# Tail of the second layer: a second pair of split left-hand tiles for tile NT-2, main products taken in halves, and reordered low-rank updates

A Trainium2 kernel in raw Bass, reviewed for correctness before it was run.

## The reference

~~~python
import numpy as np
import jax
import jax.numpy as jnp
def _softmax(x, axis=-1):
    return jax.nn.softmax(x, axis=axis)
def _gelu(x):
    return jax.nn.gelu(x, approximate=True)
def _silu(x):
    return jax.nn.silu(x)
def _sigmoid(x):
    return jax.nn.sigmoid(x)
def _layernorm(x, axis=-1, eps=1e-05):
    m = jnp.mean(x, axis=axis, keepdims=True)
    v = jnp.var(x, axis=axis, keepdims=True)
    return (x - m) / jnp.sqrt(v + eps)
def _scatter_add(tgt, idx, src, axis=0):
    return tgt.at[idx].add(src)
def _segment_sum(src, seg, n):
    return jax.ops.segment_sum(src, seg, n)
kernel_name = 'mk_adaln_ffn_d2_seqx_r4_fe49bf'
def setup_inputs(seed: int=0):
    np.random.seed(seed)
    _w = jnp.asarray
    def _rec_inputs():
        import jax
        import jax.numpy as jnp
        _rk = jax.random.key(seed)
        x = -0.000125 + 0.9999 * jax.random.normal(jax.random.fold_in(_rk, 1), (32, 64, 1024), jnp.float32)
        _lenS = 64 - jax.random.randint(jax.random.fold_in(_rk, 7), (32,), 0, max(1, 64 // 4) + 1, jnp.int32)
        _lenS2 = 64 - jax.random.randint(jax.random.fold_in(_rk, 8), (32,), 0, max(1, 64 // 4) + 1, jnp.int32)
        cond_128 = 0.0061147 + 1.02565 * jax.random.normal(jax.random.fold_in(_rk, 11), (32, 128), jnp.float32)
        fside_S_0 = -0.022604 + 0.987366 * jax.random.normal(jax.random.fold_in(_rk, 12), (64,), jnp.float32)
        return (x, cond_128, fside_S_0)
    x, cond_128, fside_S_0 = _rec_inputs()
    def _L0_cond_setup():
        import jax, jax.numpy as jnp
        import numpy as np
        K = 8
        T = 1.0
        D_EMBD = 128
        IN_C = 64
        OUT_C = 64
        BS = 32
        H = 1024
        HID = 128
        key = jax.random.key(seed)
        ks = jax.random.split(key, 10)
        s = lambda fan_in: 1.0 / np.sqrt(fan_in)
        return {'x': jax.random.normal(ks[0], (BS, IN_C, H), dtype=jnp.float32), 'embedding': jax.random.normal(ks[1], (BS, D_EMBD), dtype=jnp.float32), 'W0': jax.random.normal(ks[2], (D_EMBD, HID), dtype=jnp.float32) * s(D_EMBD), 'b0': jnp.zeros((HID,), dtype=jnp.float32), 'W1': jax.random.normal(ks[3], (HID, HID), dtype=jnp.float32) * s(HID), 'b1': jnp.zeros((HID,), dtype=jnp.float32), 'W2': jax.random.normal(ks[4], (HID, K), dtype=jnp.float32) * s(HID), 'b2': jnp.zeros((K,), dtype=jnp.float32), 'weight': jax.random.normal(ks[5], (K, OUT_C, IN_C, 1), dtype=jnp.float32) * s(IN_C), 'bias_k': jax.random.normal(ks[6], (K, OUT_C), dtype=jnp.float32) * 0.1}
    _L0_cond_all = _L0_cond_setup()
    _L0_cond_in = {k: v for k, v in _L0_cond_all.items() if k in ('W0', 'b0', 'W1', 'b1', 'W2', 'b2', 'weight', 'bias_k')}
    del _L0_cond_all
    def _L0_ffn_setup():
        import jax, jax.numpy as jnp
        import numpy as np
        TOP_K = 2
        key = jax.random.key(seed)
        k1, k2, k3 = jax.random.split(key, 3)
        B, S, H, O, E = (2048, 1, 1024, 1024, 8)
        x = jax.random.normal(k1, (B, S, H), dtype=jnp.float32)
        gate_w = jax.random.normal(k2, (H, E), dtype=jnp.float32) * 0.02
        expert_w = jax.random.normal(k3, (E, H, O), dtype=jnp.float32) * 0.02
        return {'x': x, 'gate_w': gate_w, 'expert_w': expert_w}
    _L0_ffn_all = _L0_ffn_setup()
    _L0_ffn_in = {k: v for k, v in _L0_ffn_all.items() if k in ('gate_w', 'expert_w')}
    del _L0_ffn_all
    def _L1_cond_setup():
        import jax, jax.numpy as jnp
        import numpy as np
        from jax import lax
        N, C_IN, L = (32, 64, 1024)
        C_OUT, K, GROUPS = (64, 9, 4)
        C_DIM, PAD, STRIDE = (128, 4, 1)
        key = jax.random.key(seed)
        k1, k2, k3, k4, k5 = jax.random.split(key, 5)
        x = jax.random.normal(k1, (N, C_IN, L), dtype=jnp.float32)
        c = jax.random.normal(k2, (N, C_DIM), dtype=jnp.float32)
        weight = jax.random.normal(k3, (C_OUT, C_IN // GROUPS, K), dtype=jnp.float32)
        c_weight = jax.random.normal(k4, (C_OUT, C_DIM), dtype=jnp.float32)
        bias = jax.random.normal(k5, (C_OUT,), dtype=jnp.float32)
        return {'x': x, 'c': c, 'weight': weight, 'c_weight': c_weight, 'bias': bias}
    _L1_cond_all = _L1_cond_setup()
    _L1_cond_in = {k: v for k, v in _L1_cond_all.items() if k in ('weight', 'c_weight')}
    del _L1_cond_all
    def _L1_ffn_setup():
        import jax, jax.numpy as jnp
        import numpy as np
        B, S, IN, OUT = (4, 512, 1024, 1024)
        E, K, R = (8, 2, 16)
        CAP_FACTOR = 3.0
        ALPHA = 1.0 / R
        LN_EPS = 1e-05
        key = jax.random.key(seed)
        ks = jax.random.split(key, 6)
        return {'x': jax.random.normal(ks[0], (B, S, IN), dtype=jnp.float32), 'weight': jax.random.normal(ks[1], (OUT, IN), dtype=jnp.float32) * 0.02, 'lora_A': jax.random.normal(ks[2], (E, IN, R), dtype=jnp.float32) / np.sqrt(R), 'lora_B': jax.random.normal(ks[3], (E, R, OUT), dtype=jnp.float32) * 0.02, 'gw1': jax.random.normal(ks[4], (4 * E, IN), dtype=jnp.float32) * 0.02, 'gb1': jnp.zeros((4 * E,), dtype=jnp.float32), 'ln_gamma': jnp.ones((4 * E,), dtype=jnp.float32), 'ln_beta': jnp.zeros((4 * E,), dtype=jnp.float32), 'gw2': jax.random.normal(ks[5], (E, 4 * E), dtype=jnp.float32) * 0.02, 'gb2': jnp.zeros((E,), dtype=jnp.float32)}
    _L1_ffn_all = _L1_ffn_setup()
    _L1_ffn_in = {k: v for k, v in _L1_ffn_all.items() if k in ('weight', 'lora_A', 'lora_B', 'gw1', 'gb1', 'ln_gamma', 'ln_beta', 'gw2', 'gb2')}
    del _L1_ffn_all
    return {'x': x, 'cond_128': cond_128, 'fside_S_0': fside_S_0, 'L0_cond_W0': _L0_cond_in['W0'], 'L0_cond_b0': _L0_cond_in['b0'], 'L0_cond_W1': _L0_cond_in['W1'], 'L0_cond_b1': _L0_cond_in['b1'], 'L0_cond_W2': _L0_cond_in['W2'], 'L0_cond_b2': _L0_cond_in['b2'], 'L0_cond_weight': _L0_cond_in['weight'], 'L0_cond_bias_k': _L0_cond_in['bias_k'], 'L0_ffn_gate_w': _L0_ffn_in['gate_w'], 'L0_ffn_expert_w': _L0_ffn_in['expert_w'], 'L1_cond_weight': _L1_cond_in['weight'], 'L1_cond_c_weight': _L1_cond_in['c_weight'], 'L1_ffn_weight': _L1_ffn_in['weight'], 'L1_ffn_lora_A': _L1_ffn_in['lora_A'], 'L1_ffn_lora_B': _L1_ffn_in['lora_B'], 'L1_ffn_gw1': _L1_ffn_in['gw1'], 'L1_ffn_gb1': _L1_ffn_in['gb1'], 'L1_ffn_ln_gamma': _L1_ffn_in['ln_gamma'], 'L1_ffn_ln_beta': _L1_ffn_in['ln_beta'], 'L1_ffn_gw2': _L1_ffn_in['gw2'], 'L1_ffn_gb2': _L1_ffn_in['gb2']}
def reference(x, cond_128, fside_S_0, L0_cond_W0, L0_cond_b0, L0_cond_W1, L0_cond_b1, L0_cond_W2, L0_cond_b2, L0_cond_weight, L0_cond_bias_k, L0_ffn_gate_w, L0_ffn_expert_w, L1_cond_weight, L1_cond_c_weight, L1_ffn_weight, L1_ffn_lora_A, L1_ffn_lora_B, L1_ffn_gw1, L1_ffn_gb1, L1_ffn_ln_gamma, L1_ffn_ln_beta, L1_ffn_gw2, L1_ffn_gb2):
    import jax
    import jax.numpy as jnp
    def _L0_cond_ref(x, embedding, W0, b0, W1, b1, W2, b2, weight, bias_k):
        import jax, jax.numpy as jnp
        import numpy as np
        K = 8
        T = 1.0
        D_EMBD = 128
        IN_C = 64
        OUT_C = 64
        BS = 32
        H = 1024
        HID = 128
        h = jax.nn.gelu(embedding @ W0 + b0, approximate=False)
        h = jax.nn.gelu(h @ W1 + b1, approximate=False)
        att = jax.nn.softmax((h @ W2 + b2) / T, axis=-1)
        agg_w = jnp.einsum('bk,koi->boi', att, weight[..., 0])
        agg_b = att @ bias_k
        out = jnp.einsum('boi,bih->boh', agg_w, x) + agg_b[:, :, None]
        return out
    def _L0_ffn_ref(x, gate_w, expert_w):
        import jax, jax.numpy as jnp
        import numpy as np
        TOP_K = 2
        E = gate_w.shape[-1]
        logits = jnp.einsum('bsh,he->bse', x, gate_w)
        topv, topi = jax.lax.top_k(logits, TOP_K)
        w = jax.nn.softmax(topv, axis=-1)
        onehot = jax.nn.one_hot(topi, E, dtype=x.dtype)
        w_e = jnp.einsum('bske,bsk->bse', onehot, w)
        out = jnp.einsum('bsh,eho,bse->bso', x, expert_w, w_e)
        return out
    def _L1_cond_ref(x, c, weight, c_weight, bias):
        import jax, jax.numpy as jnp
        import numpy as np
        from jax import lax
        N, C_IN, L = (32, 64, 1024)
        C_OUT, K, GROUPS = (64, 9, 4)
        C_DIM, PAD, STRIDE = (128, 4, 1)
        out = lax.conv_general_dilated(x, weight, window_strides=(STRIDE,), padding=[(PAD, PAD)], dimension_numbers=('NCH', 'OIH', 'NCH'), feature_group_count=GROUPS)
        ctx = jnp.einsum('nd,od->no', c, c_weight)
        out = out + ctx[:, :, None] + bias[None, :, None]
        return out
    def _L1_ffn_ref(x, weight, lora_A, lora_B, gw1, gb1, ln_gamma, ln_beta, gw2, gb2):
        import jax, jax.numpy as jnp
        import numpy as np
        B, S, IN, OUT = (4, 512, 1024, 1024)
        E, K, R = (8, 2, 16)
        CAP_FACTOR = 3.0
        ALPHA = 1.0 / R
        LN_EPS = 1e-05
        orig_shape = x.shape
        xf = x.reshape(-1, orig_shape[-1])
        N = xf.shape[0]
        capacity = int(CAP_FACTOR * N / E)
        h = xf @ gw1.T + gb1
        mu = jnp.mean(h, axis=-1, keepdims=True)
        var = jnp.mean((h - mu) ** 2, axis=-1, keepdims=True)
        h = (h - mu) * jax.lax.rsqrt(var + LN_EPS) * ln_gamma + ln_beta
        h = jax.nn.relu(h)
        gates = h @ gw2.T + gb2
        top_v, top_i = jax.lax.top_k(gates, K)
        top_g = jax.nn.softmax(top_v, axis=-1)
        onehot = (top_i[..., None] == jnp.arange(E)).astype(xf.dtype)
        counts = onehot.sum(axis=0)
        allowed = (counts <= capacity).astype(xf.dtype)
        w = jnp.einsum('nke,nk,ke->ne', onehot, top_g, allowed)
        main = xf @ weight.T
        tmp = jnp.einsum('ni,eir->enr', xf, lora_A)
        tmp = tmp * w.T[:, :, None]
        lora = jnp.einsum('enr,ero->no', tmp, lora_B) * ALPHA
        out = main + lora
        return out.reshape(*orig_shape[:-1], weight.shape[0])
    x = x + _L0_ffn_ref(_L0_cond_ref(x, cond_128, L0_cond_W0, L0_cond_b0, L0_cond_W1, L0_cond_b1, L0_cond_W2, L0_cond_b2, L0_cond_weight, L0_cond_bias_k), L0_ffn_gate_w, L0_ffn_expert_w)
    x = x + _L1_ffn_ref(_L1_cond_ref(x, cond_128, L1_cond_weight, L1_cond_c_weight, fside_S_0), L1_ffn_weight, L1_ffn_lora_A, L1_ffn_lora_B, L1_ffn_gw1, L1_ffn_gb1, L1_ffn_ln_gamma, L1_ffn_ln_beta, L1_ffn_gw2, L1_ffn_gb2)
    return x
_drawn_inputs = setup_inputs
def setup_inputs(seed=0):
    import zlib
    import numpy as np
    out = dict(_drawn_inputs(seed))
    spreads = {'L0_cond_b0': (0.0, 0.353),
     'L0_cond_b1': (0.0, 0.1),
     'L0_cond_b2': (0.0, 0.1),
     'L1_ffn_gb1': (0.0, 0.8),
     'L1_ffn_ln_gamma': (1.0, 0.6),
     'L1_ffn_ln_beta': (0.0, 0.647),
     'L1_ffn_gb2': (0.0, 0.1)}
    factors = {'L1_ffn_gw1': 2.678}
    for name, (base, spread) in spreads.items():
        noise = np.random.default_rng([zlib.crc32(name.encode()), seed]).standard_normal(out[name].shape)
        drawn = base * np.exp(spread * noise) if base else spread * noise
        out[name] = jnp.asarray(drawn.astype(out[name].dtype))
    for name, factor in factors.items():
        out[name] = (out[name] * factor).astype(out[name].dtype)
    return out
~~~

## The kernel before

This version passed the check below.

Parts that the change does not touch are left out, as marked.

~~~python
from contextlib import ExitStack
import numpy as np
import concourse.bass as bass
from concourse import mybir
ALU = mybir.AluOpType
ACT = mybir.ActivationFunctionType
AX = mybir.AxisListType
F32 = mybir.dt.float32
F32R = mybir.dt.float32r
I32 = mybir.dt.int32
U32 = mybir.dt.uint32
P = 128
B, CH, H = 32, 64, 1024
N = B * CH
NT = N // P
E = 8
K8 = 8
SLOTS = 2 * NT + E - 1
HC = H // P
HALF = H // 2
R = 16
HG = 4 * E
TAPS, PAD = 9, 4
PH = 8
CP = P // PH
CQ = CH // CP
WINS = (TAPS - 1 + PH - 1) // PH + 1
MW = (H + 2 * PAD) // PH
MC = H // PH // P
CAPACITY = int(3.0 * N / E)
ALPHA = 1.0 / R
TQ = NT * P // HALF
TG = NT // TQ
LN_EPS = 1e-5
QUAD = 4
QP = P // QUAD
SPARE = 640
EARLY_UPS = 11
LOADED = [2, 3, 4, 5, 6, 7]
G_AT, L_AT, R_AT = 0, 2 * E, 4 * E
QO = CH // QUAD
CREDIT, DMA_CREDIT = 1, 16
G1W = E * R + HG
def columns(widths):
    at, out = 0, {}
    for name, w in widths:
        out[name] = (at, at + w)
        at += w
    return out, at
CA, CA_W = columns([("emb", B), ("w0", P), ("w1", P), ("w2", K8), ("b0", 1), ("b1", 1), ("b2", K8), ("ident", P),
                    ("gate", HC * E), ("kbias", K8), ("half", 2), ("tri", P), ("ones", P), ("iota", P),
                    ("thr", NT - 1), ("cw", CH), ("fside", CH), ("tok", NT), ("pick", E)])
CB, CB_W = columns([("gb1", HG), ("gamma", HG), ("beta", HG), ("gb2", E), ("gw2", E * HG)])
class Chain:
    def __init__(self, eng, sem, base=0):
        self.eng, self.sem, self.base, self.n = eng, sem, base, 0
    def add(self, ins):
        ins.then_inc(self.sem, 1)
        self.n += 1
        return self.n
    def wait(self, n=None):
        self.eng.wait_ge(self.sem, self.base + (self.n if n is None else n))
    def link(self, ins):
        self.add(ins)
        self.wait()
ROW_OF = np.arange(P).reshape(2 * CQ, CP).T.reshape(-1)
def build(nc, x, x_t, kern, x_ph, consts_a, consts_b, expert_w, conv_w, down_w, lora_b, out):
    ctx = ExitStack()
    with ctx:
        def sb(name, shape, dt=F32):
            return ctx.enter_context(nc.sbuf_tensor(name, shape, dt))
        def sem(name):
            return ctx.enter_context(nc.semaphore(name))
        def dram(name, shape, dt=F32):
            return nc.dram_tensor(name, shape, dt, kind="Internal").ap()
# ... lines 76 to 78 left out
        bank = [ctx.enter_context(nc.psum_tensor(f"bank{i}", [P, 512], F32)) for i in range(8)]
# ... lines 80 to 83 left out
        def c(name, rows=P):
            a, b = CA[name]
            return ca[0:rows, a:b]
        def d(name):
            a, b = CB[name]
            return cb[:, a:b]
        with nc.sbuf_tensor("weights_1", [P, 2, HC, H], F32R) as weights_1:
            pass
        res = sb("res", [P, NT, H])
        weights = [sb("weights_0", [P, 2, HC, H], F32R), weights_1]
        w_hi = [w[:, 0] for w in weights]
        w_lo = [w[:, 1] for w in weights]
        with nc.sbuf_tensor("l_hi", [P, HC, P], F32R) as l_hi:
            with nc.sbuf_tensor("l_lo", [P, HC, P], F32R) as l_lo:
                pass
        bd = sb("bd", [P, NT, P])
        with nc.sbuf_tensor("lead", [P, 6 * H], F32):
            with nc.sbuf_tensor("twt_lo", [P, TQ, HALF], F32R) as twt_lo:
                pass
        work = sb("work", [P, 8 * H])
        def row(i, n=1):
            return work[:, i * H:(i + n) * H]
        x_sb = [res[:, t, :] for t in range(NT)]
        xt_pair = [row(2 * p, 2).rearrange("p (j k m) -> p k j m", j=2, k=HC) for p in range(2)]
        c0_sb = [row(4), row(5)]
        kern_sb = row(4, 2).rearrange("p (o i) -> p o i", o=QO)
        oh_lo = row(7)[:, 0:4 * P].rearrange("p (m n) -> p m n", m=4)
        oh_hi = row(7)[:, 4 * P:8 * P].rearrange("p (m n) -> p m n", m=4)
        raw = [row(i) for i in range(4)]
        yo = row(5)
        xg = row(4)
# ... lines 115 to 120 left out
        with nc.sbuf_tensor("twt_hi", [P, TQ, HALF], F32R) as twt_hi:
            pass
        x1p = [sb(f"x1p_{j}", [P, 2, CQ, MW]) for j in range(2)]
        raw0 = [row(6), x1p[0][:, :, :, :].rearrange("p b u w -> p (b u w)")[:, 0:H]]
        with nc.sbuf_tensor("up_hi", [P, 2, HALF], F32R) as up_hi:
            with nc.sbuf_tensor("up_lo", [P, 2, HALF], F32R) as up_lo:
                pass
        ctxb = sb("ctxb", [P, B, CH])
        early = ctxb[:, :, :].rearrange("p n o -> p (n o)")
# ... lines 130 to 136 left out
        with nc.sbuf_tensor("first_out", [P, H], F32) as first_out:
            pass
        h0 = sb("h0", [P, B])
        h1 = sb("h1", [P, B])
# ... lines 141 to 280 left out
        s_c1 = sem("s_c1")
        s_ch = sem("s_ch")
        s_cl = sem("s_cl")
        s_g1 = sem("s_g1")
        s_g1e = sem("s_g1e")
        s_ve = sem("s_ve")
        s_sd = sem("s_sd")
        s_m0 = sem("s_m0")
        s_m1 = sem("s_m1")
        s_me0 = sem("s_me0")
        s_me1 = sem("s_me1")
# ... lines 292 to 307 left out
        def slots(eng, body, pairs=E // 2):
            with eng.Fori(0, pairs) as pair:
                for odd in range(2):
                    e = pair * 2 + odd
# ... lines 312 to 314 left out
                    body(first, e, odd, True)
                    with eng.Fori(second, end) as g:
                        body(g, e, odd, False)
        def turned(it):
            return it - sum(n < it for n in LOADED)
        def block(g, b):
            rows = slice(b * CH, (b + 1) * CH)
            to = bd[rows, :, :].rearrange("i t (c b u) -> i t c b u", b=2, u=CQ)[:, :, g * QUAD:(g + 1) * QUAD, b, :]
            made = bank[g][rows, :].rearrange("i (c u t b) -> i t c u b", u=CQ, t=NT, b=2)[:, :, :, :, b]
            return to, made
        def c1_of(t):
            return c1_rows[max(t - (NT - 3), 0)] if isinstance(t, int) else c1_rows[0]
        def result(t):
            if isinstance(t, int):
                return res[:, t - 1, :] if t > 0 else first_out[:, :]
            return res[:, bass.ds(t - 1, 1), :].rearrange("p o n -> p (o n)")
        def wait_apart(eng, sem_, value):
            eng.wait_ge(sem_, value)
            eng.sem_inc(s_apart, 1)
        @program.sync
        def _(sp):
            for credited in (s_y0, s_y1, s_cst[0], s_cst[1]):
                sp.sem_inc(credited, DMA_CREDIT)
            for credited in (s_e0, s_e1, s_tb, s_g1e, s_me0, s_me1, s_a2):
                sp.sem_inc(credited, CREDIT)
# ... lines 340 to 375 left out
            def late_loads():
                sp.wait_ge(s_mlp, 16)
                sp.wait_ge(s_const, 16)
                with sp.Fori(sp.snap(sp.value_load(cum[0:1, E - 1:E], min_val=E - 1, max_val=SLOTS - 1) + 1), SLOTS + 1) as g:
                    sp.dma_start(y_d[bass.ds(sp.snap(g * P), P), :], ca[:, 0:H]).then_inc(s_rest, 16)
                sp.dma_start(cb[:, :], consts_b).then_inc(s_late, 16)
# ... lines 382 to 391 left out
            def expert(e, last, between=None):
                nxt = bass.ds(sp.snap(e * 1 + 1), 1)
                nxt2 = None if last else bass.ds(sp.snap(e * 1 + 2), 1)
                sp.wait_ge(s_lo, (e + 1) * HC + HC // 2)
                load_raw(nxt, 1)
                if between is not None:
                    between()
                if not last:
# ... lines 400 to 433 left out
            for t in range(NT - 2, NT):
                rearrange(t, t % 2, t - 1, (t - 1) * 2)
                if t == NT - 2:
                    sp.dma_start(lora_sb, lora_b).then_inc(s_lora, 16)
            def store(t, cols):
                to = out[tile_rows(t), cols].rearrange("(m c) n -> c m n", c=CP)
                sp.dma_start(to, result(t)[:, cols]).then_inc(s_out, 16)
            for t in range(EARLY_UPS):
                sp.wait_ge(s_fin, 2 * (t + 1))
# ... lines 443 to 523 left out
        def _(act):
# ... lines 525 to 534 left out
            def take_turned(it, n):
# ... lines 536 to 541 left out
                act.activation(xt_pair[it % 2][:, 4 * h:4 * h + 4, j, :],
                               bank[4][:, :].rearrange("p (k m) -> p k m", k=4), ACT.Copy).then_inc(s_xt, 1)
            def take_c0(it, j):
                act.wait_ge(s_c[j], it + 1)
                act.wait_ge(s_cst[j], it * 16 + DMA_CREDIT)
                t = it * 2 + j
                for h in range(2):
                    act.activation(c0_sb[j][:, h * HALF:(h + 1) * HALF], bank[2 * j + h][:, :], ACT.Identity,
                                   bias=aggb[:, t:t + 1]).then_inc(s_cev[j], 1)
            def round0(k):
                act.wait_ge(s_raw0[k % 2], (k // 2 + 1) * 16)
                act.activation(w_hi[0][:, k, :], raw0[k % 2], ACT.Copy).then_inc(s_hi, 1)
            for n in range(4):
                take_turned(0, n)
            act.wait_ge(s_pe0, 7)
            for g in range(QUAD // 2, QUAD):
                for b in range(2):
                    act.activation(*block(g, b), ACT.Copy).then_inc(s_bda, 1)
            act.wait_ge(s_ctx0, 1)
            act.dma_start(ctx_d, ctx0[:, :]).then_inc(s_ctxd, 16)
            act.wait_ge(s_aggb, 1)
            for it in range(NT // 2):
                last = it == NT // 2 - 1
                if not last:
                    take_turned(it + 1, 0)
                take_c0(it, 0)
                if not last:
                    for n in range(1, 4):
                        take_turned(it + 1, n)
                take_c0(it, 1)
                round0(it)
            def round_a(g):
                act.wait_ge(s_ta, g + 1)
                act.wait_ge(s_fa, g)
                act.activation(l_hi[:, 0:4, :], bank[2][:, :].rearrange("p (c m) -> p c m", c=4), ACT.Copy).then_inc(s_ha, 1)
            def round_b(g):
                act.wait_ge(s_tb, g + 1 + CREDIT)
                act.wait_ge(s_h1, g)
                act.activation(l_hi[:, 4:8, :], bank[3][:, :].rearrange("p (c m) -> p c m", c=4), ACT.Copy).then_inc(s_hb, 1)
            def round_w(e, odd, half):
                for k in range(HC // 2):
                    act.wait_ge(s_raw[k], e * 32 + (half + 1) * 16)
                    act.activation(w_hi[1 - odd][:, half * (HC // 2) + k, :], raw[k], ACT.Copy).then_inc(s_hi, 1)
            round_a(0)
            round_b(0)
# ... lines 587 to 589 left out
            def slot(g, e, odd, first):
# ... lines 591 to 594 left out
                act.wait_ge(s_y0, g * 16 + DMA_CREDIT)
                act.activation(yo[:, 0:HALF], bank[0][:, :], ACT.Copy).then_inc(s_e0, 1)
                act.wait_ge(s_e0, g + 1 + CREDIT)
                act.dma_start(y_d[rows, 0:HALF], yo[:, 0:HALF]).then_inc(s_y0, 16)
                round_a(g + 1)
                round_b(g + 1)
                act.wait_ge(s_y1, g * 16 + DMA_CREDIT)
                act.activation(yo[:, HALF:H], bank[1][:, :], ACT.Copy).then_inc(s_e1, 1)
                act.wait_ge(s_e1, g + 1 + CREDIT)
                act.dma_start(y_d[rows, HALF:H], yo[:, HALF:H]).then_inc(s_y1, 16)
                if first:
                    round_w(e, odd, 1)
            slots(act, slot)
            act.wait_ge(s_x1f, 2)
            for j in range(2):
                act.activation(res[:, j, :], x_first[j], ACT.Copy).then_inc(s_home, 1)
            def round_c(t):
                act.wait_ge(s_c1, (t + 1) * 2)
                act.wait_ge(s_m1, t)
                for h in range(2):
                    act.activation(l_hi[:, h * 4:(h + 1) * 4, :], c1_of(t)[:, h * 4:(h + 1) * 4, :], ACT.Copy).then_inc(s_ch, 1)
            def root(t):
                act.wait_ge(s_ve, t + 1)
                act.activation(sd[:, :], ve[:, :], ACT.Sqrt).then_inc(s_sd, 1)
            round_c(0)
            root(0)
            with act.Fori(1, NT - 3) as t:
                round_c(t)
                root(t)
            round_c(NT - 3)
            for t in range(NT - 3, NT):
                root(t)
            act.wait_ge(s_lora, 16)
            act.wait_ge(s_c1, NT * 2)
            for h in range(2):
                act.activation(up_hi[:, h, :], lora_sb[:, h * HALF:(h + 1) * HALF], ACT.Copy).then_inc(s_uh, 1)
            round_c(NT - 2)
            act.wait_ge(s_d2, 1)
            act.activation(we[:, :], wd[:, :], ACT.Exp).then_inc(s_ex2, 1)
            for q in range(TQ):
                act.wait_ge(s_twt, q + 1)
                act.activation(twt_hi[:, q, :], bank[4 + q][:, :], ACT.Copy).then_inc(s_th, 1)
            round_c(NT - 1)
        @program.vector
        def _(dve):
            ch = Chain(dve, s_dve0)
            dve.wait_ge(s_mlp, 16)
            dve.wait_ge(s_pe0, 3)
            ch.link(dve.tensor_tensor(at_l[:, :], bank[7][0:B, 0:K8], c("b2", B), ALU.add))
            ch.link(dve.tensor_reduce(at_m[:, :], at_l[:, :], AX.X, ALU.max))
            dve.tensor_scalar(at_n[:, :], at_m[:, :], -1.0, None, ALU.mult).then_inc(s_sm, 1)
            dve.wait_ge(s_const, 16)
            dve.tensor_reduce(gl[:, :], c("gate").rearrange("p (c e) -> p e c", e=E), AX.X, ALU.add).then_inc(s_gred, 1)
            dve.wait_ge(s_act0, 3)
            ch.link(dve.reciprocal(at_r[:, :], at_s[:, :]))
# ... lines 650 to 694 left out
            def one_hot(it, first):
                if not first:
                    dve.wait_ge(s_list, it)
                for m in range(4):
# ... lines 699 to 726 left out
            def rest0(k):
                dve.wait_ge(s_hi, k + 1)
                dve.tensor_tensor(w_lo[0][:, k, :], raw0[k % 2], w_hi[0][:, k, :].bitcast(F32), ALU.subtract).then_inc(s_lo, 1)
            ch = Chain(dve, s_chA)
            route(ch, 0)
# ... lines 732 to 760 left out
            def rest_a(g):
                dve.wait_ge(s_ha, g + 1)
                dve.tensor_tensor(l_lo[:, 0:4, :], bank[2][:, :].rearrange("p (c m) -> p c m", c=4),
                                  l_hi[:, 0:4, :].bitcast(F32), ALU.subtract).then_inc(s_la, 1)
            def rest_b(g):
                dve.wait_ge(s_hb, g + 1)
                dve.tensor_tensor(l_lo[:, 4:8, :], bank[3][:, :].rearrange("p (c m) -> p c m", c=4),
                                  l_hi[:, 4:8, :].bitcast(F32), ALU.subtract).then_inc(s_lb, 1)
            rest_a(0)
            rest_b(0)
            dve.tensor_tensor(wd[:, :], mx_all[:, :, 1], mx_all[:, :, 0], ALU.subtract).then_inc(s_wd, 1)
            dve.wait_ge(s_we, 1)
            ch.link(dve.tensor_scalar(ws[:, :], we[:, :], 1.0, None, ALU.add))
# ... lines 774 to 783 left out
            def rest_w(e, odd, half):
                for k in range(HC // 2):
                    at = half * (HC // 2) + k
                    dve.wait_ge(s_hi, e * HC + (HC + at + 1))
                    dve.tensor_tensor(w_lo[1 - odd][:, at, :], raw[k], w_hi[1 - odd][:, at, :].bitcast(F32),
                                      ALU.subtract).then_inc(s_lo, 1)
            def slot(g, e, odd, first):
                if first:
# ... lines 792 to 800 left out
            slot(last_a, E - 2, 0, True)
            with dve.Fori(dve.snap(last_a + 1), last_b) as g:
                slot(g, E - 2, 0, False)
            second = dve.value_load(near[0:1, 0:1], min_val=E, max_val=SLOTS)
            end = dve.value_load(cum[0:1, E:E + 1], min_val=E, max_val=SLOTS)
            rest_w(E - 1, 1, 0)
            with dve.Fori(dve.snap(last_b + 1), second) as g:
                rest_a(g)
                rest_b(g)
            rest_w(E - 1, 1, 1)
            with dve.Fori(second, end) as g:
                rest_a(g)
                rest_b(g)
# ... lines 814 to 822 left out
            LC = 15
# ... lines 824 to 832 left out
            def take_conv(t):
                at = 6 if isinstance(t, int) and t == NT - 1 else 4
                out4 = c1_of(t).rearrange("p k (o b u) -> p b u k o", b=2, u=CQ)
                for b in range(2):
                    dve.wait_ge(s_cv, t * 2 + b + 1)
                    if b == 0 and not isinstance(t, int):
                        dve.wait_ge(s_cl, t * 2)
                    add = ctxb[:, bass.ds(t * 2 + b, 1), :].rearrange("p n (u o) -> p (n u) o", u=CQ)
                    ps = bank[at + b][:, :].rearrange("p (u k o) -> p u k o", u=CQ, k=HC)
                    dve.tensor_tensor(out4[:, b], ps, add.unsqueeze(2).to_broadcast([P, CQ, HC, CP]), ALU.add).then_inc(s_c1, 1)
            def rest_c(t):
                for h in range(2):
                    dve.wait_ge(s_ch, t * 2 + h + 1)
                    dve.tensor_tensor(l_lo[:, h * 4:(h + 1) * 4, :], c1_of(t)[:, h * 4:(h + 1) * 4, :],
                                      l_hi[:, h * 4:(h + 1) * 4, :].bitcast(F32), ALU.subtract).then_inc(s_cl, 1)
            def gate(ch, t):
                dve.wait_ge(s_g1, t + 1)
                down = down_all[:, bass.ds(t, 1), :].rearrange("p o n -> p (o n)")
                dve.tensor_copy(down, bank[2][:, 0:E * R])
                dve.tensor_tensor(hb[:, :], bank[2][:, E * R:G1W], d("gb1"), ALU.add).then_inc(s_g1e, 1)
                wait_apart(dve, s_g1e, t + 1 + CREDIT)
                ch.add(dve.bn_stats(st[:, :], hb[:, :]))
                wait_apart(dve, s_chC, ch.base + ch.n)
                ch.link(dve.bn_aggr(mv[:, :], st[:, :]))
                dve.tensor_scalar(ve[:, :], mv[:, 1:2], LN_EPS, None, ALU.add).then_inc(s_ve, 1)
                dve.wait_ge(s_sd, t + 1)
                ch.link(dve.reciprocal(rs[:, :], sd[:, :]))
                ch.link(dve.tensor_scalar(hn[:, :], hb[:, :], mv[:, 0:1], rs[:, 0:1], ALU.subtract, ALU.mult))
                ch.link(dve.tensor_tensor(hb[:, :], hn[:, :], d("gamma"), ALU.mult))
                ch.link(dve.tensor_tensor(hn[:, :], hb[:, :], d("beta"), ALU.add))
# ... lines 863 to 876 left out
                dve.tensor_tensor(acc2v, acc2v, ohv, ALU.add).then_inc(s_a2, 1)
            def take_main(t, halves=range(2)):
                rows = res[:, bass.ds(t, 1), :].rearrange("p o (q w) -> p (o w) q", q=PH)
                to = result(t).rearrange("p (w q) -> p w q", q=PH)
                for h in halves:
                    w = slice(h * P // 2, (h + 1) * P // 2)
                    dve.wait_ge((s_m0, s_m1)[h], t + 1)
                    dve.tensor_tensor(to[:, w, :], bank[h][:, :].rearrange("p (w q) -> p w q", q=PH), rows[:, w, :],
                                      ALU.add).then_inc((s_me0, s_me1)[h], 1)
            ch = Chain(dve, s_chC)
            take_conv(0)
            dve.wait_ge(s_home, 2)
            def step(ch, t, j, it):
                rest_c(t)
                combine(ch, t + 2, j, it + 1)
                gate(ch, t)
                take_conv(t + 1)
                take_main(t)
            for t in range(2):
                step(ch, t, t, 0)
            with dve.Fori(1, NT // 2 - 2) as i:
                ch = Chain(dve, s_chC, i * (2 * LC))
                for j in range(2):
# ... lines 900 to 902 left out
            t = NT - 4
            rest_c(t)
            for j in range(2):
                combine(ch, NT - 2 + j, j, NT // 2 - 1)
            gate(ch, t)
            take_conv(t + 1)
            take_main(t)
            rest_c(NT - 3)
            gate(ch, NT - 3)
            take_conv(NT - 2)
            take_conv(NT - 1)
            gate(ch, NT - 2)
            gate(ch, NT - 1)
            take_main(NT - 3)
            rest_c(NT - 2)
            ch = Chain(dve, s_chD)
            dve.tensor_tensor(wd[:, :], mx2_all[:, :, 1], mx2_all[:, :, 0], ALU.subtract).then_inc(s_d2, 1)
            dve.wait_ge(s_ex2, 1)
            ch.link(dve.tensor_scalar(ws[:, :], we[:, :], 1.0, None, ALU.add))
            ch.link(dve.reciprocal(g2[:, :, 0], ws[:, :]))
            ch.link(dve.tensor_tensor(g2[:, :, 1], we[:, :], g2[:, :, 0], ALU.mult))
            dve.wait_ge(s_t2, 1)
            ch.link(dve.tensor_scalar(allow[:, :], bank[2][:, 0:2 * E], float(CAPACITY), None, ALU.is_le))
            oh_t = oh_all[:, :, :, :].rearrange("p t k e -> p t (k e)")
            oh_k = oh_all[:, :, :, :].rearrange("p t k e -> p (t k) e")
            ch.link(dve.tensor_tensor(oh_t, oh_t, allow[:, :].unsqueeze(1).to_broadcast([P, NT, 2 * E]), ALU.mult))
            g2v = g2[:, :, :].rearrange("p t k -> p (t k)").unsqueeze(2).to_broadcast([P, 2 * NT, E])
            ch.link(dve.tensor_tensor(oh_k, oh_k, g2v, ALU.mult))
            ch.link(dve.tensor_tensor(w2_all[:, :, :], oh_all[:, :, 0, :], oh_all[:, :, 1, :], ALU.add))
            for q in range(TQ):
                rows = down_all[:, q * TG:(q + 1) * TG, :].rearrange("p t (e r) -> p (t e) r", r=R)
                w = w2_all[:, q * TG:(q + 1) * TG, :].rearrange("p t e -> p (t e)").unsqueeze(2).to_broadcast([P, TG * E, R])
                dve.scalar_tensor_tensor(rows, rows, ALPHA, w, ALU.mult, ALU.mult).then_inc(s_tw, 1)
            for h in range(2):
                dve.wait_ge(s_uh, h + 1)
                dve.tensor_tensor(up_lo[:, h, :], lora_sb[:, h * HALF:(h + 1) * HALF], up_hi[:, h, :].bitcast(F32),
                                  ALU.subtract).then_inc(s_ul, 1)
            take_main(NT - 2)
            for q in range(TQ):
                dve.wait_ge(s_th, q + 1)
                dve.tensor_tensor(twt_lo[:, q, :], bank[4 + q][:, :], twt_hi[:, q, :].bitcast(F32),
                                  ALU.subtract).then_inc(s_tl, 1)
            rest_c(NT - 1)
            def take_up(t):
                for h in range(2):
                    half = result(t)[:, h * HALF:(h + 1) * HALF]
                    dve.wait_ge(s_up, t * 2 + h + 1)
                    dve.tensor_tensor(half, bank[2 + t % 3 * 2 + h][:, :], half, ALU.add).then_inc(s_fin, 1)
            for t in range(EARLY_UPS):
                take_up(t)
            take_main(NT - 1, [0])
            for t in range(EARLY_UPS, NT - 1):
                take_up(t)
            take_main(NT - 1, [1])
        @program.tensor
        def _(pe):
            ones = c("ones")
            ident = c("ident")
            gatec = c("gate").rearrange("p (c e) -> p c e", c=HC)
            pe.wait_ge(s_mlp, 16)
            pe.matmul(bank[0][:, 0:B], c("w0"), c("emb"), start=True, stop=True).then_inc(s_pe0, 1)
# ... lines 964 to 967 left out
            def turn_x(it, n):
                if it in LOADED:
                    return
                t, h = it * 2 + n // 2, n % 2
                if h == 0:
# ... lines 973 to 979 left out
            def gate_products(it):
                if it > 0:
                    pe.wait_ge(s_gt, it)
                if it in LOADED:
                    pe.wait_ge(s_xtl[it % 2], 16 * sum(n <= it and n % 2 == it % 2 for n in LOADED))
                else:
                    pe.wait_ge(s_xt, (turned(it) + 1) * 4)
                for k in range(HC):
# ... lines 988 to 1000 left out
            def mix(it, j, h):
                t = it * 2 + j
                if h == 0 and it in LOADED:
                    pe.wait_ge(s_x[t], 16)
                if it > 0:
                    pe.wait_ge(s_cev[j], (it - 1) * 2 + h + 1)
                mm = pe.matmul(bank[2 * j + h][:, :], bd[:, t, :], x_sb[t][:, h * HALF:(h + 1) * HALF], start=True, stop=True)
                if h == 1:
                    mm.then_inc(s_c[j], 1)
# ... lines 1010 to 1015 left out
            def ranks(it):
                pe.wait_ge(s_m, it + 1)
                pe.matmul(bank[5][:, R_AT:R_AT + 2 * E], c("tri"), msk[:, :, :].rearrange("p j e -> p (j e)"), start=True, stop=False)
                pe.matmul(bank[5][:, R_AT:R_AT + 2 * E], ones, pre[:, it * 2:it * 2 + 2, :].rearrange("p j e -> p (j e)"),
                          start=False, stop=True).then_inc(s_r, 1)
            def lists(it, first, last):
                pe.wait_ge(s_hot, it + 1)
                for m in range(4):
                    mm = pe.matmul(bank[7][:, 0:P], oh_lo[:, m, :], oh_hi[:, m, :], start=(first and m == 0), stop=(last and m == 3))
                mm.then_inc(s_list, 1)
            turn_x(0, 0)
# ... lines 1027 to 1053 left out
            for it in range(NT // 2):
                last = it == NT // 2 - 1
                if not last:
                    turn_x(it + 1, 0)
                turn_gate(it)
# ... lines 1059 to 1061 left out
                mix(it, 0, 1)
                if not last:
                    turn_x(it + 1, 1)
                    logits(it)
                mix(it, 1, 0)
                if not last:
                    turn_x(it + 1, 2)
                mix(it, 1, 1)
                if not last:
                    turn_x(it + 1, 3)
                if it > 0:
                    lists(it - 1, it == 1, False)
                if not last:
                    gate_products(it + 1)
                ranks(it)
            lists(NT // 2 - 1, False, True)
            pe.wait_ge(s_gev, NT // 2)
            pe.matmul(bank[4][:, 0:E], ones, pre[:, NT, :], start=True, stop=True).then_inc(s_cnt, 1)
            for j in range(2):
                pe.wait_ge(s_cev[j], NT)
            def transposes(g):
                pe.wait_ge(s_xg, (g + 1) * 16)
                for half, (bk, s) in enumerate(((2, s_ta), (3, s_tb))):
                    for k in range(4):
                        at = half * 4 + k
                        mm = pe.transpose(bank[bk][:, k * P:(k + 1) * P], xg[:, at * P:(at + 1) * P], ident)
                    mm.then_inc(s, 1)
            transposes(0)
            pe.wait_ge(s_cum, 1)
            def product(k, to, wh, wl, cols, more=False):
                for n, (a, b) in enumerate(((l_lo, wh), (l_hi, wh), (l_hi, wl))):
                    mm = pe.matmul(to[:, :], a[:, k, :], b[:, k, cols * HALF:(cols + 1) * HALF],
                                   start=(k == 0 and n == 0), stop=(k == HC - 1 and n == 2 and not more))
                return mm
            def slot(g, e, odd, first):
                if first:
                    pe.wait_ge(s_lo, (e + 1) * HC)
                pe.wait_ge(s_e0, g + CREDIT)
                pe.wait_ge(s_la, g + 1)
                for k in range(HC):
                    if k == 4:
                        pe.wait_ge(s_lb, g + 1)
                    mm = product(k, bank[0], w_hi[odd], w_lo[odd], 0)
                mm.then_inc(s_h0, 1)
                transposes(g + 1)
                pe.wait_ge(s_e1, g + CREDIT)
                for k in range(HC):
                    mm = product(k, bank[1], w_hi[odd], w_lo[odd], 1)
                    if k == 3:
                        mm.then_inc(s_fa, 1)
# ... lines 1112 to 1114 left out
            pe.wait_ge(s_late, 64)
            def conv(j, landed, free, to=4):
                pe.wait_ge(s_rel[j], landed)
                if free is not None:
                    pe.wait_ge(s_c1, free)
                for b in range(2):
                    for u in range(CQ):
                        for m in range(MC):
                            at = (u * MC + m) * P
                            for k in range(WINS):
                                mm = pe.matmul(bank[to + b][:, at:at + P], x1p[j][:, b, u, m * P + k:(m + 1) * P + k],
                                               conv_sb[:, k, u, :], start=(k == 0), stop=(k == WINS - 1))
                    mm.then_inc(s_cv, 1)
            def down(t):
                pe.wait_ge(s_c1, (t + 1) * 2)
                pe.wait_ge(s_g1e, t + CREDIT)
                for k in range(HC):
                    mm = pe.matmul(bank[2][:, 0:G1W], c1_of(t)[:, k, :], down_sb[:, k, :], start=(k == 0), stop=(k == HC - 1))
                mm.then_inc(s_g1, 1)
            def up(t, to, h, start):
                q, at = t // TG, (t % TG) * P
                for n, (a, b) in enumerate(((twt_lo, up_hi), (twt_hi, up_hi), (twt_hi, up_lo))):
                    mm = pe.matmul(to[:, :], a[:, q, at:at + P], b[:, h, :], start=(start and n == 0), stop=(n == 2))
                return mm
            def main(t, halves=range(2), more=False):
                for h in halves:
                    pe.wait_ge((s_me0, s_me1)[h], t + CREDIT)
                    for k in range(HC):
                        if h == 0 and k % 4 == 0:
                            pe.wait_ge(s_cl, t * 2 + k // 4 + 1)
                        mm = product(k, bank[h], w_hi[0], w_lo[0], h, more)
                    if more:
                        mm = up(t, bank[h], h, False)
                    mm.then_inc((s_m0, s_m1)[h], 1)
            pe.wait_ge(s_pad, 4)
            conv(0, PH * 16, None)
            pe.wait_ge(s_e0, total + CREDIT)
            pe.wait_ge(s_e1, total + CREDIT)
            pe.wait_ge(s_ha, total + 1)
            wait_apart(pe, s_hb, total + 1)
            with pe.Fori(0, NT // 2 - 2) as i:
                for j in range(2):
                    down(i * 2 + j)
                    conv(1 - j, (i + 1 + j) * (PH * 16), (i * 2 + j + 1) * 2)
                    main(i * 2 + j)
            down(NT - 4)
            conv(1, (NT // 2 - 1) * (PH * 16), (NT - 3) * 2)
            main(NT - 4)
            down(NT - 3)
            conv(0, NT // 2 * (PH * 16), (NT - 2) * 2)
            conv(1, NT // 2 * (PH * 16), None, 6)
            down(NT - 2)
            down(NT - 1)
            main(NT - 3)
            pe.wait_ge(s_a2, NT + CREDIT)
            pe.matmul(bank[2][:, 0:2 * E], ones, acc2[:, :], start=True, stop=True).then_inc(s_t2, 1)
            main(NT - 2)
            for q in range(TQ):
                pe.wait_ge(s_tw, q + 1)
                for t in range(q * TG, (q + 1) * TG):
                    mm = pe.transpose(bank[4 + q][:, (t % TG) * P:(t % TG + 1) * P], down_all[:, t, :], ident)
                mm.then_inc(s_twt, 1)
            def ups(tiles):
                for t in tiles:
                    if t % TG == 0:
                        pe.wait_ge(s_tl, t // TG + 1)
                    if t in (1, 2):
                        pe.wait_ge(s_tl, 2 * t)
                    if t >= 3:
                        pe.wait_ge(s_fin, (t - 2) * 2)
                    for h in range(2):
                        up(t, bank[2 + t % 3 * 2 + h], h, True).then_inc(s_up, 1)
            pe.wait_ge(s_ul, 2)
            ups(range(EARLY_UPS))
            main(NT - 1, [0], True)
            ups(range(EARLY_UPS, NT - 1))
            main(NT - 1, [1], True)
INPUTS = ["x", "x_t", "kern", "x_ph", "consts_a", "consts_b", "expert_w", "conv_w", "down_w", "lora_b"]
def lay_out(i):
    f = np.float32
    a = np.zeros((P, CA_W), f)
    b = np.zeros((P, CB_W), f)
    def put(to, where, name, v):
        lo, hi = where[name]
        to[:, lo:hi] = np.reshape(v, (-1, hi - lo)) if np.ndim(v) else v
    put(a, CA, "emb", i["cond_128"].T)
    put(a, CA, "w0", i["L0_cond_W0"])
# ... lines 1202 to 1237 left out
    def to_phases(m):
        return np.ascontiguousarray(m.reshape(*m.shape[:-1], P, PH).swapaxes(-1, -2)).reshape(m.shape)
    def by_phase(m):
        return m.reshape(MC, P, PH, -1).transpose(1, 0, 2, 3).reshape(P, HC, -1)
    down = np.concatenate([by_phase(i["L1_ffn_lora_A"].transpose(1, 0, 2).reshape(H, E * R)),
                           by_phase(i["L1_ffn_gw1"].T)], axis=2)
    x = i["x"].reshape(N, H)
    return {
        "x": x,
        "x_t": np.concatenate([x.reshape(NT // 2, 2, P, HC, P)[n].transpose(3, 0, 2, 1).reshape(P, -1) for n in LOADED]),
# ... lines 1248 to 1257 left out
def kernel(**inputs):
    import concourse.bacc as bacc
    from concourse.bass_utils import run_bass_kernel_spmd
    nc = bacc.Bacc("TRN2", target_bir_lowering=False, num_devices=1)
    laid = lay_out({k: np.asarray(v) for k, v in inputs.items()})
    arrays, args = {}, []
    for name in INPUTS:
        a = np.ascontiguousarray(laid[name])
        arrays[f"in_{name}"] = a
        args.append(nc.dram_tensor(f"in_{name}", a.shape, mybir.dt.from_np(a.dtype), kind="ExternalInput").ap())
    out = nc.dram_tensor("out_0", (N, H), F32, kind="ExternalOutput").ap()
# ... lines 1269 to 1272 left out
~~~

## The change

The change shortens the kernel's tail by letting tile NT-2 have its own high and low parts, `l_hi2` and `l_lo2`, placed in two rows of `work`. ScalarE and VectorE can then split tile NT-2 before the main product of tile NT-3 has released `l_hi` and `l_lo`. The two halves of the main products of NT-3 and NT-2 are evacuated separately, and TensorE fills its waits with low-rank updates in three groups set by `FIRST_UPS` and `EARLY_UPS`. The arithmetic stays the same.

~~~diff
--- before.py
+++ after.py
@@ -34,9 +34,10 @@
 LN_EPS = 1e-5
 QUAD = 4
 QP = P // QUAD
 SPARE = 640
-EARLY_UPS = 11
+FIRST_UPS = 7
+EARLY_UPS = 13
 LOADED = [2, 3, 4, 5, 6, 7]
 G_AT, L_AT, R_AT = 0, 2 * E, 4 * E
 QO = CH // QUAD
 CREDIT, DMA_CREDIT = 1, 16
@@ -96,11 +97,14 @@
         with nc.sbuf_tensor("l_hi", [P, HC, P], F32R) as l_hi:
             with nc.sbuf_tensor("l_lo", [P, HC, P], F32R) as l_lo:
                 pass
         bd = sb("bd", [P, NT, P])
-        with nc.sbuf_tensor("lead", [P, 6 * H], F32):
-            with nc.sbuf_tensor("twt_lo", [P, TQ, HALF], F32R) as twt_lo:
-                pass
+        with nc.sbuf_tensor("l_lo2", [P, HC, P], F32R) as l_lo2:
+            with nc.sbuf_tensor("lead_0", [P, 2 * H], F32):
+                with nc.sbuf_tensor("l_hi2", [P, HC, P], F32R) as l_hi2:
+                    with nc.sbuf_tensor("lead_1", [P, 2 * H], F32):
+                        with nc.sbuf_tensor("twt_lo", [P, TQ, HALF], F32R) as twt_lo:
+                            pass
         work = sb("work", [P, 8 * H])
         def row(i, n=1):
             return work[:, i * H:(i + n) * H]
         x_sb = [res[:, t, :] for t in range(NT)]
@@ -323,8 +327,10 @@
             made = bank[g][rows, :].rearrange("i (c u t b) -> i t c u b", u=CQ, t=NT, b=2)[:, :, :, :, b]
             return to, made
         def c1_of(t):
             return c1_rows[max(t - (NT - 3), 0)] if isinstance(t, int) else c1_rows[0]
+        def parts(t):
+            return (l_hi2, l_lo2) if isinstance(t, int) and t == NT - 2 else (l_hi, l_lo)
         def result(t):
             if isinstance(t, int):
                 return res[:, t - 1, :] if t > 0 else first_out[:, :]
             return res[:, bass.ds(t - 1, 1), :].rearrange("p o n -> p (o n)")
@@ -609,11 +615,14 @@
             for j in range(2):
                 act.activation(res[:, j, :], x_first[j], ACT.Copy).then_inc(s_home, 1)
             def round_c(t):
                 act.wait_ge(s_c1, (t + 1) * 2)
-                act.wait_ge(s_m1, t)
+                if not isinstance(t, int) or t < NT - 2:
+                    act.wait_ge(s_m1, t)
+                elif t == NT - 1:
+                    act.wait_ge(s_m1, NT - 2)
                 for h in range(2):
-                    act.activation(l_hi[:, h * 4:(h + 1) * 4, :], c1_of(t)[:, h * 4:(h + 1) * 4, :], ACT.Copy).then_inc(s_ch, 1)
+                    act.activation(parts(t)[0][:, h * 4:(h + 1) * 4, :], c1_of(t)[:, h * 4:(h + 1) * 4, :], ACT.Copy).then_inc(s_ch, 1)
             def root(t):
                 act.wait_ge(s_ve, t + 1)
                 act.activation(sd[:, :], ve[:, :], ACT.Sqrt).then_inc(s_sd, 1)
             round_c(0)
@@ -621,21 +630,22 @@
             with act.Fori(1, NT - 3) as t:
                 round_c(t)
                 root(t)
             round_c(NT - 3)
-            for t in range(NT - 3, NT):
-                root(t)
+            root(NT - 3)
+            round_c(NT - 2)
+            root(NT - 2)
+            root(NT - 1)
             act.wait_ge(s_lora, 16)
             act.wait_ge(s_c1, NT * 2)
             for h in range(2):
                 act.activation(up_hi[:, h, :], lora_sb[:, h * HALF:(h + 1) * HALF], ACT.Copy).then_inc(s_uh, 1)
-            round_c(NT - 2)
             act.wait_ge(s_d2, 1)
             act.activation(we[:, :], wd[:, :], ACT.Exp).then_inc(s_ex2, 1)
+            round_c(NT - 1)
             for q in range(TQ):
                 act.wait_ge(s_twt, q + 1)
                 act.activation(twt_hi[:, q, :], bank[4 + q][:, :], ACT.Copy).then_inc(s_th, 1)
-            round_c(NT - 1)
         @program.vector
         def _(dve):
             ch = Chain(dve, s_dve0)
             dve.wait_ge(s_mlp, 16)
@@ -842,10 +852,10 @@
                     dve.tensor_tensor(out4[:, b], ps, add.unsqueeze(2).to_broadcast([P, CQ, HC, CP]), ALU.add).then_inc(s_c1, 1)
             def rest_c(t):
                 for h in range(2):
                     dve.wait_ge(s_ch, t * 2 + h + 1)
-                    dve.tensor_tensor(l_lo[:, h * 4:(h + 1) * 4, :], c1_of(t)[:, h * 4:(h + 1) * 4, :],
-                                      l_hi[:, h * 4:(h + 1) * 4, :].bitcast(F32), ALU.subtract).then_inc(s_cl, 1)
+                    dve.tensor_tensor(parts(t)[1][:, h * 4:(h + 1) * 4, :], c1_of(t)[:, h * 4:(h + 1) * 4, :],
+                                      parts(t)[0][:, h * 4:(h + 1) * 4, :].bitcast(F32), ALU.subtract).then_inc(s_cl, 1)
             def gate(ch, t):
                 dve.wait_ge(s_g1, t + 1)
                 down = down_all[:, bass.ds(t, 1), :].rearrange("p o n -> p (o n)")
                 dve.tensor_copy(down, bank[2][:, 0:E * R])
@@ -912,10 +922,10 @@
             take_conv(NT - 2)
             take_conv(NT - 1)
             gate(ch, NT - 2)
             gate(ch, NT - 1)
-            take_main(NT - 3)
             rest_c(NT - 2)
+            take_main(NT - 3, [0])
             ch = Chain(dve, s_chD)
             dve.tensor_tensor(wd[:, :], mx2_all[:, :, 1], mx2_all[:, :, 0], ALU.subtract).then_inc(s_d2, 1)
             dve.wait_ge(s_ex2, 1)
             ch.link(dve.tensor_scalar(ws[:, :], we[:, :], 1.0, None, ALU.add))
@@ -932,24 +942,28 @@
             for q in range(TQ):
                 rows = down_all[:, q * TG:(q + 1) * TG, :].rearrange("p t (e r) -> p (t e) r", r=R)
                 w = w2_all[:, q * TG:(q + 1) * TG, :].rearrange("p t e -> p (t e)").unsqueeze(2).to_broadcast([P, TG * E, R])
                 dve.scalar_tensor_tensor(rows, rows, ALPHA, w, ALU.mult, ALU.mult).then_inc(s_tw, 1)
+            take_main(NT - 3, [1])
             for h in range(2):
                 dve.wait_ge(s_uh, h + 1)
                 dve.tensor_tensor(up_lo[:, h, :], lora_sb[:, h * HALF:(h + 1) * HALF], up_hi[:, h, :].bitcast(F32),
                                   ALU.subtract).then_inc(s_ul, 1)
-            take_main(NT - 2)
+            rest_c(NT - 1)
+            take_main(NT - 2, [0])
             for q in range(TQ):
                 dve.wait_ge(s_th, q + 1)
                 dve.tensor_tensor(twt_lo[:, q, :], bank[4 + q][:, :], twt_hi[:, q, :].bitcast(F32),
                                   ALU.subtract).then_inc(s_tl, 1)
-            rest_c(NT - 1)
             def take_up(t):
                 for h in range(2):
                     half = result(t)[:, h * HALF:(h + 1) * HALF]
                     dve.wait_ge(s_up, t * 2 + h + 1)
                     dve.tensor_tensor(half, bank[2 + t % 3 * 2 + h][:, :], half, ALU.add).then_inc(s_fin, 1)
-            for t in range(EARLY_UPS):
+            for t in range(FIRST_UPS):
+                take_up(t)
+            take_main(NT - 2, [1])
+            for t in range(FIRST_UPS, EARLY_UPS):
                 take_up(t)
             take_main(NT - 1, [0])
             for t in range(EARLY_UPS, NT - 1):
                 take_up(t)
@@ -1087,10 +1101,10 @@
                         mm = pe.transpose(bank[bk][:, k * P:(k + 1) * P], xg[:, at * P:(at + 1) * P], ident)
                     mm.then_inc(s, 1)
             transposes(0)
             pe.wait_ge(s_cum, 1)
-            def product(k, to, wh, wl, cols, more=False):
-                for n, (a, b) in enumerate(((l_lo, wh), (l_hi, wh), (l_hi, wl))):
+            def product(k, to, wh, wl, cols, more=False, left=(l_hi, l_lo)):
+                for n, (a, b) in enumerate(((left[1], wh), (left[0], wh), (left[0], wl))):
                     mm = pe.matmul(to[:, :], a[:, k, :], b[:, k, cols * HALF:(cols + 1) * HALF],
                                    start=(k == 0 and n == 0), stop=(k == HC - 1 and n == 2 and not more))
                 return mm
             def slot(g, e, odd, first):
@@ -1141,9 +1155,9 @@
                     pe.wait_ge((s_me0, s_me1)[h], t + CREDIT)
                     for k in range(HC):
                         if h == 0 and k % 4 == 0:
                             pe.wait_ge(s_cl, t * 2 + k // 4 + 1)
-                        mm = product(k, bank[h], w_hi[0], w_lo[0], h, more)
+                        mm = product(k, bank[h], w_hi[0], w_lo[0], h, more, parts(t))
                     if more:
                         mm = up(t, bank[h], h, False)
                     mm.then_inc((s_m0, s_m1)[h], 1)
             pe.wait_ge(s_pad, 4)
@@ -1167,9 +1181,9 @@
             down(NT - 1)
             main(NT - 3)
             pe.wait_ge(s_a2, NT + CREDIT)
             pe.matmul(bank[2][:, 0:2 * E], ones, acc2[:, :], start=True, stop=True).then_inc(s_t2, 1)
-            main(NT - 2)
+            main(NT - 2, [0])
             for q in range(TQ):
                 pe.wait_ge(s_tw, q + 1)
                 for t in range(q * TG, (q + 1) * TG):
                     mm = pe.transpose(bank[4 + q][:, (t % TG) * P:(t % TG + 1) * P], down_all[:, t, :], ident)
@@ -1184,9 +1198,11 @@
                         pe.wait_ge(s_fin, (t - 2) * 2)
                     for h in range(2):
                         up(t, bank[2 + t % 3 * 2 + h], h, True).then_inc(s_up, 1)
             pe.wait_ge(s_ul, 2)
-            ups(range(EARLY_UPS))
+            ups(range(FIRST_UPS))
+            main(NT - 2, [1])
+            ups(range(FIRST_UPS, EARLY_UPS))
             main(NT - 1, [0], True)
             ups(range(EARLY_UPS, NT - 1))
             main(NT - 1, [1], True)
 INPUTS = ["x", "x_t", "kern", "x_ph", "consts_a", "consts_b", "expert_w", "conv_w", "down_w", "lora_b"]
~~~

## The check

The check is the build for the chip, then a run in the instruction-level simulator with its race detector on. The run must end, and the outputs must be finite and agree with the reference within bounds. The ways it can end:

A. it passes
B. a data race: two accesses to the same memory (SBUF, PSUM or DRAM) that nothing orders, a PSUM bank conflict among them
C. a semaphore race: a wait that different increments can meet, or an increment or clear that is not ordered with a wait and can change what the wait sees
D. deadlock or hang: instructions wait on each other for ever, whether the build finds the cycle, the simulator stops, or the run times out
E. NaN or inf turns up in an output or on the way
F. wrong values: finite, but they differ from the reference by more than the check allows
G. a read of memory that was never written or still holds another tile's data, or an access out of bounds
H. the build refuses the kernel: no space, an operand or instruction that the hardware rules do not allow, or a check of the builder such as low-precision accumulation
I. the chip stops the program with an error

## The review, before the run

Constants: NT=16, HC=8, TQ=TG=4.

**Placement.** `l_lo2`, `lead_0`, `l_hi2`, `lead_1` and `twt_lo` take 4+8+4+8+8 = 32 KiB, which is exactly `work`. So `l_lo2` is row 0, `l_hi2` is row 3, and `twt_lo` stays on rows 6-7. The late users of rows 0-5 (`c1_rows`, `lora_sb`, the gather buffers) are not shown. Skipping rows 1, 2, 4 and 5 fits `c1` rows plus `lora_sb`. ACT writes row 3 only after `s_c1` >= 30, which follows both final `combine` calls. Plausible, not provable here.

**l_hi/l_lo reuse.** `round_c(15)` waits `act.wait_ge(s_m1, NT - 2)`, so main(13), the last reader of `l_hi`/`l_lo`, is finished. `rest_c(15)` inherits that through `s_ch`. Tile 14 uses the new pair, so dropping its `s_m1` wait is safe. Register-valued t still selects the old pair.

**Counts.** `s_ch` and `s_cl` still rise two per tile, in tile order. main(14,[0]) needs `s_cl` 29 and 30, and main(15,[0]) needs 31 and 32. main(14,[1]) has no `s_cl` wait, but half 0 has already waited. `s_me0` and `s_me1` thresholds are 15 for tile 14 and 16 for tile 15, each met by the matching earlier `take_main` half. SP's visible store loop reads the same `EARLY_UPS`.

**Deadlock.**
- main(13) needs only `rest_c(13)` and `take_main(12)`.
- `s_d2`, Exp and chain D need main(13) and the count matmul.
- main(14,[0]) needs `take_main(13,[0])` and `rest_c(14)`, both ahead of chain D.
- The transposes need `s_tw`.
- ups(0..6) need `s_ul`, `s_tl` and `s_fin` up to 8.
- main(14,[1]) needs `take_main(13,[1])`, already issued.
- ups(10) needs `s_fin` 16, which is take_up(7), after `take_main(14,[1])`; that needs only main(14,[1]).

No cycle.

**PSUM.** Banks 0 and 1 are guarded by `s_me0`/`s_me1`. Banks 2-7 keep their `s_tl` and `s_fin` guards. main(14,[1]) between updates touches only bank 1.

**The `res` rows: least trusted.** `take_main(t)` reads `res[:, t]` through `"p o (q w) -> p (o w) q"`, so each half reads strided columns across the whole row. It writes a contiguous half of `result(t)`, which is `res[:, t-1]`.

`take_main(13,[1])` reads `res[:, 13]` at columns q*128+64..127. `take_main(14,[0])` writes `res[:, 13]` columns 0..511. They overlap at q = 0..3, 256 columns.

In the old order, `rest_c(14)` and chain D's links lay between the two. Now the VectorE sequence is `take_main(NT - 3, [1])`, two `up_lo`, `rest_c(NT - 1)`, `take_main(NT - 2, [0])`. The waits in between are:
- `s_uh`: ACT, before Exp.
- `s_ch` 31 and 32: ACT had last heard from VectorE at `s_d2`, before `take_main(13,[1])`.
- `s_m0` >= 15: PE had waited `s_me0` >= 15 and `s_cl` >= 30, both incremented earlier. The first PE wait on `s_me1` >= 15 is in main(14,[1]), later still.

So no semaphore carries the completion of `take_main(13,[1])` to `take_main(14,[0])`; only VectorE program order separates them. This code does not rely on program order elsewhere: `Chain.link` waits after dependent operations, and `take_conv` waits on VectorE's own `s_cl` before overwriting `c1_rows[0]`, a same-engine write after read. The hardware would probably produce right values, but a detector that orders accesses by semaphores would report this pair.

The other split is covered. `take_main(14,[1])` reads `res[:, 14]` before `take_main(15,[0])` writes it. `s_fin` 16 carries that order through PE and `s_up`. take_up(13) and take_up(14) are covered the same way.

**Numerics and build.** The product order (lo·hi, hi·hi, hi·lo) is unchanged. Shapes and dtypes of the new pair match the old. No uninitialised read was found.

Chances: A 0.42, B 0.47, C 0.02, D 0.02, E 0.01, F 0.02, G 0.02, H 0.01, I 0.01.

Forecast: B.

## The result

The version failed with a data race.

~~~text
RaceCondition: Single-core race (core 0)
WRITE(res) without proper synchronization with prior op READ(res) which is DVE instruction #843, but this WRITE is only synchronized with DVE instructions through #838.
Prior Instruction I-2772 : DVE TensorTensor wait:S[s_m1]>=14 out=[dt.float32@res_set+12800:[[16384, 128], [1, 512]]] in=[dt.float32@bank1_set:[[512, 128], [1, 512]], dt.float32@res_set+13376:[[16384, 128], [1, 64], [128, 8]]] op=AluOpType.add  update:S[s_me1]++1
Current Instruction I-2782 : DVE TensorTensor wait:S[s_m0]>=15 out=[dt.float32@res_set+13312:[[16384, 128], [1, 512]]] in=[dt.float32@bank0_set:[[512, 128], [1, 512]], dt.float32@res_set+14336:[[16384, 128], [1, 64], [128, 8]]] op=AluOpType.add  update:S[s_me0]++1
~~~

## The repair

A later version passed the same check. Against the failing version:

~~~diff
--- before.py
+++ after.py
@@ -943,18 +943,19 @@
                 rows = down_all[:, q * TG:(q + 1) * TG, :].rearrange("p t (e r) -> p (t e) r", r=R)
                 w = w2_all[:, q * TG:(q + 1) * TG, :].rearrange("p t e -> p (t e)").unsqueeze(2).to_broadcast([P, TG * E, R])
                 dve.scalar_tensor_tensor(rows, rows, ALPHA, w, ALU.mult, ALU.mult).then_inc(s_tw, 1)
             take_main(NT - 3, [1])
             for h in range(2):
                 dve.wait_ge(s_uh, h + 1)
                 dve.tensor_tensor(up_lo[:, h, :], lora_sb[:, h * HALF:(h + 1) * HALF], up_hi[:, h, :].bitcast(F32),
                                   ALU.subtract).then_inc(s_ul, 1)
             rest_c(NT - 1)
+            dve.wait_ge(s_me1, NT - 2 + CREDIT)
             take_main(NT - 2, [0])
             for q in range(TQ):
                 dve.wait_ge(s_th, q + 1)
                 dve.tensor_tensor(twt_lo[:, q, :], bank[4 + q][:, :], twt_hi[:, q, :].bitcast(F32),
                                   ALU.subtract).then_inc(s_tl, 1)
             def take_up(t):
                 for h in range(2):
                     half = result(t)[:, h * HALF:(h + 1) * HALF]
                     dve.wait_ge(s_up, t * 2 + h + 1)
~~~

## Why

The two instructions can be identified from the message. `take_main(t)` reads `res[:, t]` in strided form and writes a contiguous half of `result(t)`, which is `res[:, t-1]`.

- Prior, I-2772: it waits `s_m1` >= 14, so t = 13, half 1. It writes 12800 = 12·1024 + 512, the upper half of row 12. It reads 13376 = 13·1024 + 64 with `[1, 64], [128, 8]`, which is columns q·128+64 to q·128+127 of row 13. This is `take_main(NT - 3, [1])`.
- Current, I-2782: it waits `s_m0` >= 15, so t = 14, half 0. It writes 13312 = 13·1024, columns 0 to 511 of row 13. This is `take_main(NT - 2, [0])`.

They overlap at q = 0 to 3, 256 columns of row 13. It is a write after a read on one engine.

Before the change, both halves of tile 13 were evacuated ahead of chain D. Each `ch.link` there waits on a later VectorE increment, so all earlier VectorE work was covered before tile 14's evacuation. The change moves half 1 of tile 13 below chain D and the four `scalar_tensor_tensor` operations, and keeps half 0 above them.

After the move, VectorE's own last wait that covers its past is the link on `w2_all`, which comes before the read. The waits between the pair carry older knowledge:

- `s_uh`: ACT raises it before the Exp.
- `s_ch` 31 and 32: `round_c(15)` follows ACT's wait on `s_d2`, which VectorE raises before chain D.
- `s_m0` >= 15: before that product PE had waited `s_me0` >= 15, raised by `take_main(NT - 3, [0])`, and `s_cl` up to 30, raised by `rest_c(14)`. Both are above chain D.

The message agrees: the read is #843 and the write is synchronised only through #838. If the numbers count engine operations alone, the four `scalar_tensor_tensor` operations are #839 to #842 and #838 is the `w2_all` link. That mapping is inferred, because the print does not say what it counts.

The repair adds one line, `dve.wait_ge(s_me1, NT - 2 + CREDIT)`, in front of `take_main(NT - 2, [0])`. The threshold is 14 + 1 = 15. SP gives `s_me1` one credit, and half 1 of tiles 0 to 13 adds fourteen. Value 15 is therefore reached exactly when `take_main(NT - 3, [1])` has completed, because the next increment, from `take_main(NT - 2, [1])`, lies later in VectorE's program.

This is a cure and not a mask: the write cannot start until the conflicting read has completed and posted its increment. It adds no cycle, since the awaited operation stands earlier on the same queue. The other lines printed in the repair are unchanged context.

The repaired version keeps the second tile pair, the new `FIRST_UPS` and `EARLY_UPS`, and the other half-splits, and it passes. None of those was a fault for this check. What the evidence does not settle is whether the failing version's values were right, since the detector stopped it, and what the extra wait costs in time.

## On a chip

Harm on a chip is unlikely, and no chip run is shown. The Trainium skill's page "VectorE: DVE Perf Modes" describes a pipeline flush after each operation and reports stale data for a read after a write between consecutive operations, removed by one intervening operation. Here it is a write after a read with four VectorE operations between, a case that page does not measure, so harmlessness is an inference.

## The review in hindsight

The review named the exact pair and the right letter. The deciding step was to work out the two index sets, "They overlap at q = 0..3, 256 columns", and then to ask of each wait between the two operations what its sender had last heard from VectorE. That gave "no semaphore carries the completion of `take_main(13,[1])` to `take_main(14,[0])`", which is what the tool reported.

It also read the kernel's own habits correctly. `Chain.link` and the self-wait on `s_cl` in `take_conv` showed that same-engine order is made with semaphores here.

The one weakness is the spread of chances, 0.47 against 0.42 for passing. With every path closed and those self-waits visible, the code supported a firmer forecast.

Its finding on the other split also stands: the split of tile 14 is ordered through `s_fin` 16, PE and `s_up`, and the repaired version passes with that part untouched.

## What to carry to other kernels

When one operation is split and a part is moved past other work on the same engine, list the semaphore waits it has jumped over, since some may have ordered it against a later operation by accident. For an in-place shift in which step t reads row t and writes row t-1, check each half of one step against each half of the next, with the strides written out. For the waiting engine's own earlier work, a wait on another engine's semaphore covers only what that other engine had learned through its waits, directly or by way of a third engine, before it signalled. This race detector does not accept program order on VectorE as ordering for a write after a read, so the write needs an explicit drain or a semaphore wait that carries the read's completion, either on the engine's own count or by a chain through another engine.
